# A change to a kernel

A Trainium2 kernel in raw Bass. Each change is traced through the code before it is run; then its result is given, and at the end why.

## The inputs

From the reference program:

~~~python
kernel_name = 'mk_lm_tower_d1_tok_ids512_r4_62af30'
~~~

The reference program's inputs, by name, type and shape:

~~~text
x: int32 [8, 512]
L0_tok_W: float32 [128, 50257]
L0_attn_P: float32 [8, 128, 128]
L0_attn_Q: float32 [8, 128, 128]
L0_attn_gamma: float32 [128]
L0_attn_beta: float32 [128]
L0_attn_W1: float32 [256, 128]
L0_attn_b1: float32 [256]
L0_attn_W2: float32 [128, 256]
L0_attn_b2: float32 [128]
L0_attn_Wp: float32 [128, 128]
L0_attn_bp: float32 [128]
L0_ffn_gate_w: float32 [64, 128]
L0_ffn_w1: float32 [64, 128, 64]
L0_ffn_w3: float32 [64, 128, 64]
L0_ffn_w2: float32 [64, 64, 128]
L0_ffn_sw1: float32 [128, 128]
L0_ffn_sw3: float32 [128, 128]
L0_ffn_sw2: float32 [128, 128]
~~~

## The kernel

This version passes the check below. Parts that the changes do not touch are left out, as marked.

~~~python
from contextlib import ExitStack
import concourse.bass as bass
from concourse import mybir
from concourse.alu_op_type import AluOpType as ALU
ACT = mybir.ActivationFunctionType
AXES = mybir.AxisListType
F32 = mybir.dt.float32
F32R = mybir.dt.float32r
BF16 = mybir.dt.bfloat16
I32 = mybir.dt.int32
U32 = mybir.dt.uint32
P = 128
TOP_K = 2
CAP = 256
ROUTE_SCALE = 2.5
LN_EPS = 1e-5
PADDING_IDX = 0
# ... lines 18 to 47 stand in the diff
    TILES = NB * C
    H = qT.shape[1]
    E = gateT.shape[1]
    EH = ew2.shape[1]
    PAIRS = E // 2
# ... lines 53 to 59 stand in the diff
    xbuf_v = xbuf.rearrange("(q e p r) d -> q p e (r d)", e=2, p=P, r=2)
    ybuf_v = ybuf.rearrange("(q e p r) d -> q p e (r d)", e=2, p=P, r=2)
    ZW = 1024
    PLACES = 4
    xbuf_z = xbuf.rearrange("(z p r) d -> z p (r d)", p=P, r=ZW // D)
    NZ = SLOTS * D // (P * ZW)
    ctx = ExitStack()
    with ctx:
        def sb(name, shape, dt=F32):
            return ctx.enter_context(nc.sbuf_tensor(name, shape, dt))
        def sem(name):
            return ctx.enter_context(nc.semaphore(name))
# ... lines 72 to 94 left out
        stats1, mv1 = sb("stats1", [P, C, 6]), sb("mv1", [P, C, 2])
        var1, rstd1, shift1 = sb("var1", [P, C]), sb("rstd1", [P, C]), sb("shift1", [P, C])
        xn = sb("xn", [P, C, D])
        x_hi, x_lo = sb("x_hi", [P, C, D], F32R), sb("x_lo", [P, C, D], F32R)
        xt_hi, xt_lo = sb("xt_hi", [P, S], F32R), sb("xt_lo", [P, S], F32R)
# ... lines 100 to 102 left out
        qz_hi, qz_lo = sb("qz_hi", [P, H, S], F32R), sb("qz_lo", [P, H, S], F32R)
# ... lines 104 to 108 left out
        z0 = sb("z0", [P, C, D])
        zt = sb("zt", [P, S])
        m1 = sb("m1", [P, 2, S])
# ... lines 112 to 118 stand in the diff
        index2 = sb("index2", [P, TOP_K, C])
        chosen = sb("chosen", [P, TOP_K, C, E])
        chosen_pos = sb("chosen_pos", [P, TOP_K, C, E])
        either = sb("either", [P, C, E], BF16)
        seen, seen_new = sb("seen", [P, E], BF16), sb("seen_new", [P, E])
# ... lines 124 to 128 left out
        slot_out = sb("slot_out", [P, TOP_K * C], I32)
# ... lines 130 to 141 left out
        banks = [ctx.enter_context(nc.psum_tensor(f"bank{k}", [P, S], F32)) for k in range(8)]
# ... lines 143 to 151 left out
        p_hi_made, p_lo_made = sem("p_hi_made"), sem("p_lo_made")
# ... lines 153 to 159 left out
        ln1_stats, ln1_mean, ln1_var = sem("ln1_stats"), sem("ln1_mean"), sem("ln1_var")
        ln1_rstd, ln1_shift, xn_ready = sem("ln1_rstd"), sem("ln1_shift"), sem("xn_ready")
        x_hi_ready, x_split = sem("x_hi_ready"), sem("x_split")
        xt_ready = sem("xt_ready")
        front_full, front_hi, front_free = sem("front_full"), sem("front_hi"), sem("front_free")
        state_step, state_hi, state_split = sem("state_step"), sem("state_hi"), sem("state_split")
        masked = sem("scores_masked")
        full = {n: sem(f"{n}_full") for n in BACK}
        free = {n: sem(f"{n}_free") for n in BACK}
# ... lines 169 to 171 left out
        ln3_rstd, ln3_shift, xf_ready = sem("ln3_rstd"), sem("ln3_shift"), sem("xf_ready")
        top_found, index_found, index_float = sem("top_found"), sem("index_found"), sem("index_float")
# ... lines 174 to 180 stand in the diff
        w13_landed = [sem(f"w13_landed{k}") for k in range(PLACES)]
        w2_landed = [sem(f"w2_landed{k}") for k in range(PLACES)]
# ... lines 183 to 192 left out
        def wait(eng, s, value):
            if not (isinstance(value, int) and value <= 0):
                eng.wait_ge(s, value)
        def carried(eng):
            eng.sem_inc(wait_carried, 1)
# ... lines 198 to 200 left out
        def _(sp):
# ... lines 202 to 240 left out
        def _(pool):
# ... lines 242 to 254 left out
            def gather(i, c):
                if c == 0:
                    wait(pool, emb_landed, i * (16 * C))
                    pool.tensor_copy(ids_now[:], ids_sb[:, tile_slice(i)]).then_inc(ids_copied, 1)
                    pool.wait_ge(ids_copied, i + 1)
                    wait(pool, emb_masked, i * C)
                    carried(pool)
                pool.indirect_dma_start(
                    out=gathered[:, c, :], out_offset=None, in_=embed,
                    in_offset=bass.IndirectOffsetOnAxis(ap=ids_now[:, c:c + 1], axis=0)).then_inc(emb_landed, 16)
            def inverse_deviation(out_ap, var, var_ready, ready, n):
                pool.wait_ge(var_ready, n)
                pool.tensor_tensor(out_ap[:], var[:], minus_half[:], ALU.pow).then_inc(ready, 1)
            def begin_stream(i):
                pool.wait_ge(emb_masked, i * C + C)
                pool.tensor_tensor(stream[:, tile_slice(i), :], emb[:],
                                   bp_sb[:].unsqueeze(1).broadcast_to([P, C, D]), ALU.add).then_inc(stream_begun, 1)
            def x_low(i):
                pool.wait_ge(x_hi_ready, i + 1)
                pool.tensor_tensor(x_lo[:], xn[:], x_hi[:].bitcast(F32), ALU.subtract).then_inc(x_split, 1)
            def state_low(i):
# ... lines 276 to 313 stand in the diff
            inverse_deviation(rstd1, var1, ln1_var, ln1_rstd, 1)
# ... lines 315 to 328 stand in the diff
                pool.wait_ge(slot_copied, i + 1)
                carried(pool)
                for m in range(TOP_K * C):
                    pool.indirect_dma_start(
                        out=y_got[k][:, m, :], out_offset=None, in_=ybuf,
                        in_offset=bass.IndirectOffsetOnAxis(ap=slot_now[k][:, m:m + 1], axis=0)).then_inc(y_landed[k], 16)
# ... lines 335 to 343 left out
        def _(act):
            act.preload_act_table(ACT.Sigmoid)
            def embed_in(i):
                act.wait_ge(emb_landed, i * (16 * C) + 16 * C)
                wait(act, xn_ready, i * C)
                wait(act, stream_begun, i)
                for c in range(C):
                    act.activation(emb[:, c, :], gathered[:, c, :], ACT.Copy,
                                   scale=not_pad[:, bass.ds(i * C + c, 1)]).then_inc(emb_masked, 1)
            def normalise(i):
                act.wait_ge(ln1_shift, i + 1)
                wait(act, x_split, i)
                for c in range(C):
# ... lines 357 to 368 stand in the diff
                wait(act, free["Y"], i)
                act.copy(xt[:], banks[front_bank("T1")][:]).then_inc(xt_ready, 1)
            def ln_mid_apply(n):
                act.wait_ge(ln2_shift, n)
                for c in range(C):
                    op = act.activation(z0[:, c, :], banks[back_bank("T2")][:, c * D:(c + 1) * D], ACT.Identity,
                                        scale=rstd2[:, c:c + 1], bias=shift2[:, c:c + 1])
                op.then_inc(free["T2"], 1)
            def gamma_beta(n):
                act.wait_ge(full["T3"], n)
                act.activation(zt[:], banks[back_bank("T3")][:], ACT.Identity, bias=beta_sb[:], scale=gamma_sb[:]).then_inc(free["T3"], 1)
            def relu(n, j):
                name = "W1a" if j == 0 else "W1b"
                act.wait_ge(full[name], n)
# ... lines 383 to 393 stand in the diff
            def gate_sigmoid(n):
                act.wait_ge(full["G"], n)
                act.activation(scores[:], banks[back_bank("G")][:, 0:C * E].rearrange("p (c e) -> p c e", e=E),
                               ACT.Sigmoid).then_inc(free["G"], 1)
            def shared_sigmoid(n):
# ... lines 399 to 415 stand in the diff
                            if behind:
                                gamma_beta(i)
# ... lines 418 to 444 stand in the diff
            batch(0, True, False)
            act.wait_ge(w_small, 16 * SMALL)
            with act.Fori(1, NB - 1) as i:
                batch(i, True, True)
            batch(NB - 1, False, True)
            ln_mid_apply(NB)
            gamma_beta(NB)
            relu(NB, 0)
            relu(NB, 1)
            ln_last_apply(NB, NB - 1)
# ... lines 455 to 460 stand in the diff
                act.activation(silu[k % 2][EH:P, :], banks[2 + k][0:EH, :], ACT.Silu).then_inc(silu_ready, 1)
            def y_out(q, k):
                act.wait_ge(y_full, q + 1)
                wait(act, y_stored[k], q * (16 // PLACES) - k * (16 // PLACES))
                act.activation(y_sb[k][:].rearrange("p e n -> p (e n)"), banks[6 + k % 2][:], ACT.Copy).then_inc(y_ready, 1)
            def y_store(q, k):
                act.wait_ge(y_ready, q + 1)
                act.dma_start(ybuf_v[bass.ds(q, 1)].rearrange("q p e n -> p (q e) n"), y_sb[k][:]).then_inc(y_stored[k], 16)
# ... lines 469 to 483 left out
            y_store(PAIRS - 1, PLACES - 1)
        @block.vector
# ... lines 486 to 494 stand in the diff
                for c in range(C):
                    dve.bn_stats(stats[:, c, :], source[:, c, :]).then_inc(s_stats, 1)
                dve.wait_ge(s_stats, n * C)
                carried(dve)
# ... lines 499 to 502 left out
            def shift(out_ap, mv, rstd, rstd_ready, ready, n):
                dve.wait_ge(rstd_ready, n)
                dve.scalar_tensor_tensor(out_ap[:], mv[:, :, 0], -1.0, rstd[:], ALU.mult, ALU.mult).then_inc(ready, 1)
            def ln_first(i):
                dve.wait_ge(emb_masked, i * C + C)
# ... lines 508 to 520 stand in the diff
                dve.tensor_tensor(state[:, 1, :], state[:, 0, :], b[:, D:2 * D], ALU.add).then_inc(state_step, 1)
                dve.wait_ge(state_step, i * 3 + 2)
                dve.tensor_tensor(state[:, 2, :], state[:, 1, :], b[:, 2 * D:3 * D], ALU.add).then_inc(state_step, 1)
                dve.wait_ge(state_step, i * 3 + 3)
                dve.sem_inc(front_free, 1)
            def residual(n):
                dve.wait_ge(full["Y"], n)
                dve.wait_ge(xt_ready, n)
                dve.tensor_tensor(vt[:], banks[back_bank("Y")][:], xt[:], ALU.add).then_inc(free["Y"], 1)
            def ln_mid(n):
                dve.wait_ge(full["T2"], n)
                v = banks[back_bank("T2")][:].rearrange("p (c d) -> p c d", d=D)
                mean_var(stats2, mv2, var2, v, ln2_stats, ln2_mean, ln2_var, n)
            def mlp_out(n):
                dve.wait_ge(full["W2"], n)
                dve.scalar_tensor_tensor(z2t[:], banks[back_bank("W2")][:], b2_sb[:], zt[:], ALU.add, ALU.add).then_inc(free["W2"], 1)
            def attn_out(n, i):
                dve.wait_ge(full["WP"], n)
                dve.wait_ge(stream_begun, n)
                h = stream[:, tile_slice(i), :]
                dve.tensor_tensor(h, banks[back_bank("WP")][:].rearrange("p (c d) -> p c d", d=D), h, ALU.add).then_inc(free["WP"], 1)
            def ln_last(n, i):
                dve.wait_ge(free["WP"], n)
                carried(dve)
                for c in range(C):
                    dve.bn_stats(stats3[:, c, :], stream[:, bass.ds(i * C + c, 1), :].rearrange("p a d -> p (a d)")).then_inc(ln3_stats, 1)
                dve.wait_ge(ln3_stats, n * C)
                carried(dve)
                for c in range(C):
                    dve.bn_aggr(mv3[:, c, :], stats3[:, c, :]).then_inc(ln3_mean, 1)
                dve.wait_ge(ln3_mean, n * C)
                dve.tensor_scalar(var3[:], mv3[:, :, 1], LN_EPS, None, ALU.add).then_inc(ln3_var, 1)
            def choose(n):
                dve.wait_ge(free["G"], n)
                carried(dve)
                for c in range(C):
                    dve.max(top8[:, c, :], scores[:, c, :]).then_inc(top_found, 1)
                dve.wait_ge(top_found, n * C)
                carried(dve)
                for c in range(C):
# ... lines 561 to 566 stand in the diff
                                  ALU.is_equal).then_inc(chosen_made, 1)
# ... lines 568 to 576 stand in the diff
                dve.sem_inc(free["C"], 1)
                dve.tensor_reduce(seen_new[:], either[:].rearrange("p c e -> p e c"), AXES.X, ALU.add).then_inc(seen_sum, 1)
                dve.wait_ge(pos_made, n * 3 - 1)
# ... lines 580 to 585 stand in the diff
                dve.wait_ge(kept_made, n * 2)
                dve.scalar_tensor_tensor(slot_f[:], index2[:], float(CAP), pos_in[:], ALU.mult, ALU.add).then_inc(slot_made, 1)
                dve.tensor_scalar(slot_drop[:], kept[:], -float(DROPPED), float(DROPPED), ALU.mult, ALU.add).then_inc(slot_made, 1)
                dve.wait_ge(slot_made, n * 2)
                dve.tensor_tensor(slot_out[:].rearrange("p (k c) -> p k c", c=C), slot_f[:], slot_drop[:], ALU.add).then_inc(slots_ready, 1)
                dve.tensor_copy(pair_slot[:, bass.ds(i, 1), :].rearrange("p b (k c) -> p (b k) c", c=C), slot_f[:])
                tops = top8[:, :, 0:TOP_K].rearrange("p c k -> p k c")
# ... lines 593 to 598 left out
                dve.tensor_tensor(weight[:], tops, top_inv[:].unsqueeze(1).broadcast_to([P, TOP_K, C]), ALU.mult).then_inc(weight_step, 1)
# ... lines 600 to 602 left out
            def shared_gate(n):
                dve.wait_ge(sig_ready, n)
                dve.tensor_tensor(gated[:], banks[back_bank("S1")][:], sig[:], ALU.mult).then_inc(free["S1"], 1)
                dve.wait_ge(free["S1"], n)
                dve.wait_ge(full["S3"], n)
                dve.tensor_tensor(hs[:], banks[back_bank("S3")][:], gated[:], ALU.mult).then_inc(free["S3"], 1)
            def shared_add(n, i):
# ... lines 610 to 675 stand in the diff
                wait(dve, gu_full, q - 1)
                dve.tensor_copy(rows_t[k % 2], banks[k % 2][:].rearrange("p (m s) -> p m s", s=P)).then_inc(rows_t_ready, 1)
            def hidden_of(q, k):
                dve.wait_ge(silu_ready, q + 1)
                wait(dve, y_full, q - 1)
                dve.tensor_tensor(hidden[k % 2][EH:P, :], banks[2 + k][EH:P, :], silu[k % 2][EH:P, :], ALU.mult).then_inc(hidden_ready, 1)
# ... lines 682 to 713 left out
        def _(pe):
            def product(out_ap, pairs, start=True, stop=True):
                last = None
                for n, (ah, al, bh, bl) in enumerate(pairs):
                    pe.matmul(out_ap, ah, bh, start=start and n == 0, stop=False)
                    pe.matmul(out_ap, ah, bl, start=False, stop=False)
# ... lines 720 to 731 stand in the diff
                    op = pe.transpose(dst[:, c * P:(c + 1) * P], src(c), identity[:])
                return op
            def t1(i):
                b = front_slot(i, "T1")
                pe.wait_ge(xn_ready, i * C + C)
                transposes(b, lambda c: xn[:, c, :]).then_inc(front_full, 1)
            def qz(i, h):
                b = front_slot(i, f"Q{h}")
                product(b[:], [(q_hi[:, h, :], q_lo[:, h, :], xt_hi[:], xt_lo[:])]).then_inc(front_full, 1)
            def outer(i):
# ... lines 742 to 745 left out
                op.then_inc(front_full, 1)
            def score(i, k):
                c, g = k // 2, k % 2
                b = front_slot(i, f"SC{k}")
                at = (slice(None), slice(HG * g, HG * g + HG), slice(c * P, (c + 1) * P))
                xs = slice(c * P, (c + 1) * P)
                product(b[:].rearrange("p (a b) -> p a b", b=P),
                        [(xt_hi[:, xs], xt_lo[:, xs], qz_hi[at], qz_lo[at])]).then_inc(front_full, 1)
            def weighted(i, k):
                c, g = k // 2, k % 2
                b = front_slot(i, f"U{k}")
                at = (slice(None), slice(HG * g, HG * g + HG), slice(c * P, (c + 1) * P))
                pe.wait_ge(masked, i * GROUPS + k + 1)
                pairs = [(x_hi[:, c, :], x_lo[:, c, :], sc_hi[:, k % 4], sc_lo[:, k % 4])]
                if c:
                    if k == 2:
                        pe.wait_ge(state_split, i + 1)
                    pairs.append((st_hi[:, c - 1, :], st_lo[:, c - 1, :], qz_hi[at], qz_lo[at]))
# ... lines 764 to 770 stand in the diff
                pe.wait_ge(free["Y"], n)
                transposes(b, lambda c: vt[:, c * P:(c + 1) * P]).then_inc(full["T2"], 1)
            def t3(n):
                b = back_slot(n, "T3")
                pe.wait_ge(free["T2"], n)
                transposes(b, lambda c: z0[:, c, :]).then_inc(full["T3"], 1)
            def mlp_in(n):
                pe.wait_ge(free["T3"], n)
# ... lines 779 to 781 left out
            def mlp_down(n):
                b = back_slot(n, "W2")
                pe.wait_ge(free["W1b"], n)
                pe.matmul(b[:], w2_sb[:, 0, :], m1[:, 0, :], start=True, stop=False)
                pe.matmul(b[:], w2_sb[:, 1, :], m1[:, 1, :], start=False, stop=True).then_inc(full["W2"], 1)
            def project(n):
# ... lines 788 to 791 left out
                op.then_inc(full["WP"], 1)
            def t4(n):
                b = back_slot(n, "T4")
                pe.wait_ge(xf_ready, n)
                transposes(b, lambda c: xf[:, c, :]).then_inc(full["T4"], 1)
            def gate(n):
                b = back_slot(n, "G")
                pe.wait_ge(free["T4"], n)
                for c in range(C):
                    op = pe.matmul(b[:, c * E:(c + 1) * E], xft[:, c * P:(c + 1) * P], gate_sb[:], start=True, stop=True)
                op.then_inc(full["G"], 1)
            def shared_in(n):
                for name, w in (("S1", sw1_sb), ("S3", sw3_sb)):
# ... lines 805 to 811 stand in the diff
                for c in range(C):
                    for before in range(c):
                        pe.matmul(b[:, c * E:(c + 1) * E], ones[:], either[:, before, :], start=False, stop=False)
                op = pe.matmul(b[:, 0:C * E], ones[:], seen[:].unsqueeze(1).broadcast_to([P, C, E]), start=False, stop=True)
# ... lines 816 to 843 stand in the diff
                for k in range(2, GROUPS):
                    score(i, k)
                    if behind:
                        if k == 2:
                            mlp_in(i)
                        if k == 3:
# ... lines 850 to 883 stand in the diff
                wait(pe, rows_t_ready, q - 1)
                for m in range(4):
                    op = pe.transpose(banks[k % 2][:, m * P:(m + 1) * P],
                                      rows[k][:, m // 2, (m % 2) * D:(m % 2 + 1) * D], identity[:])
                op.then_inc(rows_t_full, 1)
            def gate_up(q, k):
                pe.wait_ge(rows_t_ready, q + 1)
                pe.wait_ge(w13_landed[k], q * (16 // PLACES) - k * (16 // PLACES) + 16)
                wait(pe, hidden_ready, q - (PLACES - 1))
# ... lines 893 to 896 left out
            def down(q, k):
                pe.wait_ge(hidden_ready, q + 1)
                pe.wait_ge(w2_landed[k], q * (16 // PLACES) - k * (16 // PLACES) + 16)
                wait(pe, y_ready, q - 1)
                for m in range(4):
                    op = pe.matmul(banks[6 + k % 2][:, m * D:(m + 1) * D], hidden[k % 2][EH:P, m * P:(m + 1) * P],
                                   w2e[k][EH:P, m // 2, :], start=True, stop=True)
                op.then_inc(y_full, 1)
            def expert_step(p, k):
                if not (isinstance(p, int) and p + 3 >= PAIRS):
                    rows_in(p + 3, (k + 3) % PLACES)
# ... lines 908 to 914 stand in the diff
            gate_up(1, 1)
            for p in range(PLACES):
                expert_step(p, p)
            with pe.Fori(1, PAIRS // PLACES - 1) as g:
# ... lines 919 to 922 left out
def kernel(**inputs):
# ... lines 924 to 929 left out
    e, _, eh = a["L0_ffn_w1"].shape
# ... lines 931 to 962 left out
~~~

## The check

Each version is built for the chip and then run in the instruction-level simulator with its race detector on. The run must end, and the outputs must be finite and agree with the reference within bounds. A version can fail by a data race, a semaphore race, a deadlock, NaN or inf, wrong values, a read of memory that it has not written, or a refusal by the build. The simulator fills memory that was never written with NaN and refuses most reads of bytes that still belong to an earlier tile.

## Change 1, to the kernel above

~~~diff
--- before.py
+++ after.py
@@ -18,30 +18,35 @@
 DROPPED = 1 << 20
 HEADS = 8
 GROUPS = 8
-FRONT = ["T1"] + [f"Q{_h}" for _h in range(HEADS)] + ["SC0", "X", "SC1"]
+FRONT = [f"Q{_h}" for _h in range(HEADS)] + ["SC0", "X", "SC1"]
 for _k in range(GROUPS - 2):
     FRONT += [f"SC{_k + 2}", f"U{_k}"]
-FRONT += ["U6", "U7"]
-BACK = ["Y", "T2", "T3", "W1a", "W1b", "W2", "WP", "T4", "G", "S1", "S3", "C", "SW2"]
+FRONT += ["U6", "T1", "U7"]
 NF = len(FRONT)
 FRONT_BANKS = 5
-BACK_BANKS = 3
 def front_bank(name):
     return FRONT.index(name) % FRONT_BANKS
-def front_before(name):
+def front_count(i, name):
+    if name == "T1":
+        return 1 if isinstance(i, int) and i == 0 else (i - 1) * NF + (FRONT.index("T1") + 2)
+    return i * NF + (FRONT.index(name) + 2 - (name == "U7" and isinstance(i, int) and i == LAST_BATCH))
+def front_before(i, name):
+    if name == "T1":
+        i = i - 1
     at = FRONT.index(name)
     if at >= FRONT_BANKS:
-        return at - FRONT_BANKS + 1
+        return i * NF + (at - FRONT_BANKS + 2)
     last = max(k for k in range(NF) if k % FRONT_BANKS == at)
-    return last + 1 - NF
+    return i * NF + (last + 2 - NF)
+LAST_BATCH = 7
+BACK = {
+    "Y": (0, "G", -1), "W1b": (0, "Y", 0), "WP": (0, "W1b", 0), "G": (0, "WP", 0),
+    "SW2": (1, "S3", 0), "T3": (1, "SW2", -1), "C": (1, "T3", 1), "T4": (1, "C", -1), "S3": (1, "T4", 0),
+    "T2": (2, "S1", -1), "W1a": (2, "T2", 0), "W2": (2, "W1a", 0), "S1": (2, "W2", 0),
+}
+LAST_C_BANK = 4
 def back_bank(name):
-    return FRONT_BANKS + BACK.index(name) % BACK_BANKS
-def back_before(name):
-    at = BACK.index(name)
-    if at >= BACK_BANKS:
-        return BACK[at - BACK_BANKS], False
-    last = max(k for k in range(len(BACK)) if k % BACK_BANKS == at)
-    return BACK[last], True
+    return FRONT_BANKS + BACK[name][0]
 def tower(nc, ids, embed, pT, qT, gamma, beta, w1T, b1, w2T, b2, wpT, bp, gateT, ew13, ew2, sw1, sw3, sw2, out):
     NB, S, D = out.shape
     C = S // P
@@ -53,7 +58,7 @@
     SLOTS = E * CAP
     HG = H // 2
     SCORE_SCALE = 1.0 / (H * float(D) ** 0.5)
-    assert D == P and C == 4 and H == HEADS and H * C // HG == GROUPS and CAP == 2 * P and EH == P // 2
+    assert NB == LAST_BATCH + 1 and D == P and C == 4 and H == HEADS and H * C // HG == GROUPS and CAP == 2 * P and EH == P // 2
     out_v = out.rearrange("b (c p) d -> b p c d", p=P)
     xbuf = nc.dram_tensor("expert_rows_in", (SLOTS, D), F32, kind="Internal").ap()
     ybuf = nc.dram_tensor("expert_rows_out", (SLOTS, D), F32, kind="Internal").ap()
@@ -112,7 +117,7 @@
         z2t = sb("z2t", [P, S])
         stats3, mv3 = sb("stats3", [P, C, 6]), sb("mv3", [P, C, 2])
         var3, rstd3, shift3 = sb("var3", [P, C]), sb("rstd3", [P, C]), sb("shift3", [P, C])
-        xf = sb("xf", [P, C, D])
+        xf, xf_send = sb("xf", [P, C, D]), sb("xf_send", [P, C, D])
         xft = sb("xft", [P, S])
         scores = sb("scores", [P, C, E])
         top8, index8 = sb("top8", [P, C, 8]), sb("index8", [P, C, 8], U32)
@@ -174,7 +179,7 @@
         chosen_made, either_made = sem("chosen_made"), sem("either_made")
         seen_sum, seen_made = sem("seen_sum"), sem("seen_made")
         pos_made, kept_made, slot_made = sem("pos_made"), sem("kept_made"), sem("slot_made")
-        slots_ready, rows_sent = sem("slots_ready"), sem("rows_sent")
+        slots_ready, send_ready, rows_sent = sem("slots_ready"), sem("send_ready"), sem("rows_sent")
         weight_step, weight_ready = sem("weight_step"), sem("weight_ready")
         sig_ready, gated_ready = sem("sig_ready"), sem("gated_ready")
         rows_landed = [sem(f"rows_landed{k}") for k in range(PLACES)]
@@ -276,38 +281,43 @@
                 pool.wait_ge(state_hi, i + 1)
                 pool.tensor_tensor(st_lo[:], state[:], st_hi[:].bitcast(F32), ALU.subtract).then_inc(state_split, 1)
             def mask(i, k):
-                pool.wait_ge(front_free, i * NF + FRONT.index(f"SC{k}") + 1)
+                pool.wait_ge(front_free, front_count(i, f"SC{k}"))
                 carried(pool)
                 pool.affine_select(out=sc_hi[:, k % 4], in_=sc_hi[:, k % 4].bitcast(F32), compare_op=ALU.is_ge,
                                    fill=0.0, base=0, pattern=[[0, HG], [1, P]], channel_multiplier=-1)
                 pool.affine_select(out=sc_lo[:, k % 4], in_=sc_lo[:, k % 4].bitcast(F32), compare_op=ALU.is_ge,
                                    fill=0.0, base=0, pattern=[[0, HG], [1, P]], channel_multiplier=-1).then_inc(masked, 1)
-            def dispatch(n):
-                pool.wait_ge(slots_ready, n)
-                carried(pool)
-                for m in range(TOP_K * C):
-                    pool.indirect_dma_start(
-                        out=xbuf, out_offset=bass.IndirectOffsetOnAxis(ap=slot_out[:, m:m + 1], axis=0),
-                        in_=xf[:, m % C, :], in_offset=None,
-                        bounds_check=SLOTS - 1, oob_is_err=False).then_inc(rows_sent, 16)
-            def batch(i, more, behind):
+            def dispatch(n, m):
+                if m == 0:
+                    pool.wait_ge(send_ready, n)
+                    pool.wait_ge(slots_ready, n)
+                    carried(pool)
+                pool.indirect_dma_start(
+                    out=xbuf, out_offset=bass.IndirectOffsetOnAxis(ap=slot_out[:, m:m + 1], axis=0),
+                    in_=xf_send[:, m % C, :], in_offset=None,
+                    bounds_check=SLOTS - 1, oob_is_err=False).then_inc(rows_sent, 16)
+            def batch(i, more, behind, routed):
+                if more:
+                    for c in range(C):
+                        gather(i + 1, c)
                 if behind:
                     inverse_deviation(rstd2, var2, ln2_var, ln2_rstd, i)
                 for k in range(GROUPS):
                     mask(i, k)
                     if k == 1:
                         state_low(i)
-                    if k < C and more:
-                        gather(i + 1, k)
+                    if k == 3 and more:
+                        inverse_deviation(rstd1, var1, ln1_var, ln1_rstd, i + 2)
                     if k == 4 and behind:
                         inverse_deviation(rstd3, var3, ln3_var, ln3_rstd, i)
-                    if k == 6 and more:
-                        inverse_deviation(rstd1, var1, ln1_var, ln1_rstd, i + 2)
+                    if k >= 3 and routed:
+                        dispatch(i - 1, k - 3)
                 if more:
                     begin_stream(i + 1)
                     x_low(i + 1)
-                if behind:
-                    dispatch(i)
+                if routed:
+                    for m in range(5, TOP_K * C):
+                        dispatch(i - 1, m)
             pool.wait_ge(w_ids, 16)
             for c in range(C):
                 gather(0, c)
@@ -315,14 +325,18 @@
             pool.wait_ge(w_bp, 16)
             begin_stream(0)
             x_low(0)
-            batch(0, True, False)
+            batch(0, True, False, False)
+            batch(1, True, True, False)
             pool.wait_ge(zero_filled, 16 * NZ)
-            with pool.Fori(1, NB - 1) as i:
-                batch(i, True, True)
-            batch(NB - 1, False, True)
+            with pool.Fori(2, NB - 1) as i:
+                batch(i, True, True, True)
+            batch(NB - 1, False, True, True)
             inverse_deviation(rstd2, var2, ln2_var, ln2_rstd, NB)
+            for m in range(TOP_K * C):
+                dispatch(NB - 1, m)
             inverse_deviation(rstd3, var3, ln3_var, ln3_rstd, NB)
-            dispatch(NB)
+            for m in range(TOP_K * C):
+                dispatch(NB, m)
             def fetch(i, k):
                 wait(pool, tiles_done, i - 1)
                 pool.tensor_copy(slot_now[k][:], pair_slot[:, bass.ds(i, 1), :].rearrange("p b m -> p (b m)")).then_inc(slot_copied, 1)
@@ -357,12 +371,13 @@
                     act.activation(xn[:, c, :], emb[:, c, :], ACT.Identity, scale=rstd1[:, c:c + 1],
                                    bias=shift1[:, c:c + 1]).then_inc(xn_ready, 1)
             def x_high(i):
-                wait(act, front_full, i * NF)
+                if not isinstance(i, int) or i > 0:
+                    act.wait_ge(front_full, front_count(i - 1, "U7"))
                 act.wait_ge(xn_ready, i * C + C)
                 act.copy(x_hi[:], xn[:]).then_inc(x_hi_ready, 1)
             def leading(i, name, dst, scale=1.0):
                 b = banks[front_bank(name)]
-                act.wait_ge(front_full, i * NF + FRONT.index(name) + 1)
+                act.wait_ge(front_full, front_count(i, name))
                 src = b[:] if len(dst.shape) == 2 else b[:].rearrange("p (a b) -> p a b", b=P)
                 act.activation(dst, src, ACT.Copy, scale=scale).then_inc(front_hi, 1)
             def keep_xt(i):
@@ -383,11 +398,15 @@
                 act.activation(m1[:, j, :], banks[back_bank(name)][:], ACT.Relu, bias=b1_sb[:, j:j + 1]).then_inc(free[name], 1)
             def ln_last_apply(n, i):
                 act.wait_ge(ln3_shift, n)
-                wait(act, rows_sent, (n - 1) * (16 * TOP_K * C))
+                wait(act, send_ready, n - 1)
                 for c in range(C):
                     op = act.activation(xf[:, c, :], stream[:, bass.ds(i * C + c, 1), :].rearrange("p a d -> p (a d)"),
                                         ACT.Identity, scale=rstd3[:, c:c + 1], bias=shift3[:, c:c + 1])
                 op.then_inc(xf_ready, 1)
+            def send_copy(n):
+                act.wait_ge(xf_ready, n)
+                wait(act, rows_sent, (n - 1) * (16 * TOP_K * C))
+                act.copy(xf_send[:], xf[:]).then_inc(send_ready, 1)
             def copy_xft(n):
                 act.wait_ge(full["T4"], n)
                 act.activation(xft[:], banks[back_bank("T4")][:], ACT.Copy).then_inc(free["T4"], 1)
@@ -399,17 +418,19 @@
                 act.wait_ge(full["S1"], n)
                 act.activation(sig[:], banks[back_bank("S1")][:], ACT.Sigmoid).then_inc(sig_ready, 1)
             def batch(i, more, behind):
-                leading(i, "T1", xt_hi[:])
-                leading(i, "Q0", qz_hi[:, 0, :], SCORE_SCALE)
-                keep_xt(i)
-                for name in FRONT[FRONT.index("Q1"):]:
+                for name in FRONT:
                     k = int(name[-1]) if name != "X" else 0
-                    if name.startswith("Q"):
+                    if name == "T1":
+                        if more:
+                            leading(i + 1, "T1", xt_hi[:])
+                    elif name.startswith("Q"):
                         leading(i, name, qz_hi[:, k, :], SCORE_SCALE)
-                        if name == "Q5" and behind:
-                            ln_mid_apply(i)
+                        if name == "Q0":
+                            keep_xt(i)
                     elif name.startswith("SC"):
                         leading(i, name, sc_hi[:, k % 4])
+                        if name == "SC0" and behind:
+                            ln_mid_apply(i)
                         if name == "SC1":
                             act.wait_ge(state_step, i * 3 + 3)
                             act.copy(st_hi[:], state[:]).then_inc(state_hi, 1)
@@ -418,27 +439,30 @@
                         if name == "SC2" and behind:
                             relu(i, 0)
                             relu(i, 1)
-                        if name == "SC5" and more:
+                        if name == "SC3" and more:
                             embed_in(i + 1)
                         if name == "SC6" and behind:
                             ln_last_apply(i, i - 1)
-                        if name == "SC7" and behind:
-                            copy_xft(i)
                     elif name.startswith("U"):
                         c, g = k // 2, k % 2
                         leading(i, name, ut_hi[:, HG * g:HG * g + HG, c * P:(c + 1) * P])
+                        if name == "U4" and more:
+                            normalise(i + 1)
                         if name == "U5" and behind:
+                            copy_xft(i)
+                        if name == "U7" and behind:
                             gate_sigmoid(i)
                             shared_sigmoid(i)
-                        if name == "U6" and more:
-                            normalise(i + 1)
                 if more:
                     x_high(i + 1)
+                if behind:
+                    send_copy(i)
             act.wait_ge(pad_made, 1)
             embed_in(0)
             act.wait_ge(w_q, 16)
             act.copy(q_hi[:], raw_q[:]).then_inc(q_hi_made, 1)
             normalise(0)
+            leading(0, "T1", xt_hi[:])
             x_high(0)
             act.wait_ge(w_p, 16)
             act.copy(p_hi[:], raw_p[:]).then_inc(p_hi_made, 1)
@@ -455,6 +479,7 @@
             copy_xft(NB)
             gate_sigmoid(NB)
             shared_sigmoid(NB)
+            send_copy(NB)
             def silu_of(q, k):
                 act.wait_ge(gu_full, q + 1)
                 wait(act, hidden_ready, q - 1)
@@ -486,9 +511,6 @@
         def _(dve):
             dve.wait_ge(w_ids, 16)
             dve.tensor_scalar(not_pad[:], ids_sb[:], float(PADDING_IDX), None, ALU.not_equal).then_inc(pad_made, 1)
-            for name in BACK:
-                if name in [back_before(x)[0] for x in BACK if back_before(x)[1]]:
-                    dve.sem_inc(free[name], 1)
             dve.sem_inc(seen_made, 1)
             def mean_var(stats, mv, var, source, s_stats, s_mean, s_var, n):
                 carried(dve)
@@ -508,13 +530,18 @@
                 mean_var(stats1, mv1, var1, emb, ln1_stats, ln1_mean, ln1_var, i + 1)
             def rest(i, name, hi, lo, scale=1.0):
                 b = banks[front_bank(name)]
-                at = FRONT.index(name)
-                dve.wait_ge(front_hi, i * (NF - 1) + (at + 1 if at < FRONT.index("X") else at))
+                count = front_count(i, name)
+                after_x = FRONT.index(name) > FRONT.index("X")
+                if name == "T1":
+                    count = count - i if isinstance(i, int) else (i - 1) * (NF - 1) + (FRONT.index("T1") + 1)
+                else:
+                    count = i * (NF - 1) + (count - i * NF if isinstance(i, int) else FRONT.index(name) + 2) - after_x
+                dve.wait_ge(front_hi, count)
                 src = b[:] if len(hi.shape) == 2 else b[:].rearrange("p (a b) -> p a b", b=P)
                 dve.scalar_tensor_tensor(lo, src, scale, hi.bitcast(F32), ALU.mult, ALU.subtract).then_inc(front_free, 1)
             def states(i):
                 b = banks[front_bank("X")]
-                dve.wait_ge(front_full, i * NF + FRONT.index("X") + 1)
+                dve.wait_ge(front_full, front_count(i, "X"))
                 wait(dve, state_split, i)
                 dve.tensor_copy(state[:, 0, :], b[:, 0:D]).then_inc(state_step, 1)
                 dve.wait_ge(state_step, i * 3 + 1)
@@ -561,6 +588,7 @@
                     dve.max_index(index8[:, c, :], top8[:, c, :], scores[:, c, :]).then_inc(index_found, 1)
                 dve.wait_ge(index_found, n * C)
                 dve.tensor_copy(index2[:], index8[:, :, 0:TOP_K].rearrange("p c k -> p k c")).then_inc(index_float, 1)
+            def choose_either(n):
                 dve.wait_ge(index_float, n)
                 dve.tensor_tensor(chosen[:], index2[:].unsqueeze(3).broadcast_to([P, TOP_K, C, E]),
                                   expert_iota[:].unsqueeze(1).unsqueeze(1).broadcast_to([P, TOP_K, C, E]),
@@ -568,9 +596,9 @@
                 dve.wait_ge(chosen_made, n)
                 dve.tensor_tensor(either[:], chosen[:, 0], chosen[:, 1], ALU.add).then_inc(either_made, 1)
                 dve.wait_ge(either_made, n)
-            def route(n, i):
+            def route(n):
                 dve.wait_ge(full["C"], n)
-                before = banks[back_bank("C")][:, 0:C * E].rearrange("p (c e) -> p c e", e=E)
+                before = banks[LAST_C_BANK if n is NB else back_bank("C")][:, 0:C * E].rearrange("p (c e) -> p c e", e=E)
                 for k in range(TOP_K):
                     op = dve.tensor_tensor(chosen_pos[:, k], before, chosen[:, k], ALU.mult)
                     op.then_inc(pos_made, 1)
@@ -580,6 +608,7 @@
                 dve.tensor_reduce(pos[:], chosen_pos[:], AXES.X, ALU.add).then_inc(pos_made, 1)
                 dve.wait_ge(seen_sum, n)
                 dve.tensor_tensor(seen[:], seen[:], seen_new[:], ALU.add).then_inc(seen_made, 1)
+            def slots(n, i):
                 dve.wait_ge(pos_made, n * 3)
                 dve.tensor_scalar(kept[:], pos[:], float(CAP), None, ALU.is_lt).then_inc(kept_made, 1)
                 dve.tensor_scalar(pos_in[:], pos[:], float(CAP - 1), None, ALU.min).then_inc(kept_made, 1)
@@ -610,66 +639,81 @@
                 dve.wait_ge(full["SW2"], n)
                 h = stream[:, tile_slice(i), :]
                 dve.tensor_tensor(h, banks[back_bank("SW2")][:].rearrange("p (c d) -> p c d", d=D), h, ALU.add).then_inc(free["SW2"], 1)
-            def batch(i, more, behind):
-                rest(i, "T1", xt_hi[:], xt_lo[:])
-                if behind:
-                    residual(i)
-                for name in FRONT[FRONT.index("Q0"):]:
+            def batch(i, more, behind, routed):
+                for name in FRONT:
                     k = int(name[-1]) if name != "X" else 0
-                    if name.startswith("Q"):
+                    if name == "T1":
+                        if more:
+                            rest(i + 1, "T1", xt_hi[:], xt_lo[:])
+                    elif name.startswith("Q"):
                         rest(i, name, qz_hi[:, k, :], qz_lo[:, k, :], SCORE_SCALE)
+                        if name == "Q1" and routed:
+                            shared_add(i - 1, i - 2)
                         if name == "Q2" and behind:
                             ln_mid(i)
-                        if name == "Q5" and behind:
+                        if name == "Q7" and behind:
                             shift(shift2, mv2, rstd2, ln2_rstd, ln2_shift, i)
                     elif name == "X":
                         states(i)
+                        if routed:
+                            choose_either(i - 1)
                     elif name.startswith("SC"):
                         rest(i, name, sc_hi[:, k % 4], sc_lo[:, k % 4])
-                        if name == "SC3" and behind:
-                            mlp_out(i)
-                        if name == "SC4" and behind:
-                            attn_out(i, i - 1)
-                            ln_last(i, i - 1)
-                        if name == "SC6" and behind:
-                            shift(shift3, mv3, rstd3, ln3_rstd, ln3_shift, i)
+                        if name == "SC3":
+                            if behind:
+                                mlp_out(i)
+                            if routed:
+                                route(i - 1)
+                        if name == "SC4":
+                            if behind:
+                                attn_out(i, i - 1)
+                                ln_last(i, i - 1)
+                            if more:
+                                ln_first(i + 1)
+                        if name == "SC5" and routed:
+                            slots(i - 1, i - 2)
+                        if name == "SC6":
+                            if behind:
+                                shift(shift3, mv3, rstd3, ln3_rstd, ln3_shift, i)
+                            if more:
+                                shift(shift1, mv1, rstd1, ln1_rstd, ln1_shift, i + 2)
                     else:
                         c, g = k // 2, k % 2
                         at = (slice(None), slice(HG * g, HG * g + HG), slice(c * P, (c + 1) * P))
                         rest(i, name, ut_hi[at], ut_lo[at])
-                        if name == "U4" and more:
-                            ln_first(i + 1)
-                        if name == "U5":
-                            if more:
-                                shift(shift1, mv1, rstd1, ln1_rstd, ln1_shift, i + 2)
-                            if behind:
-                                choose(i)
-                                shared_gate(i)
                 if behind:
-                    route(i, i - 1)
-                    shared_add(i, i - 1)
+                    shared_gate(i)
+                    choose(i)
+                residual(i + 1)
             ln_first(0)
             shift(shift1, mv1, rstd1, ln1_rstd, ln1_shift, 1)
             dve.wait_ge(q_hi_made, 1)
             dve.tensor_tensor(q_lo[:], raw_q[:], q_hi[:].bitcast(F32), ALU.subtract).then_inc(q_lo_made, 1)
+            rest(0, "T1", xt_hi[:], xt_lo[:])
             dve.wait_ge(p_hi_made, 1)
             dve.tensor_tensor(p_lo[:], raw_p[:], p_hi[:].bitcast(F32), ALU.subtract).then_inc(p_lo_made, 1)
-            batch(0, True, False)
+            batch(0, True, False, False)
             dve.wait_ge(w_small, 16 * SMALL)
             dve.wait_ge(const_made, 6)
-            with dve.Fori(1, NB - 1) as i:
-                batch(i, True, True)
-            batch(NB - 1, False, True)
-            residual(NB)
+            batch(1, True, True, False)
+            with dve.Fori(2, NB - 1) as i:
+                batch(i, True, True, True)
+            batch(NB - 1, False, True, True)
             ln_mid(NB)
+            shared_add(NB - 1, NB - 2)
             shift(shift2, mv2, rstd2, ln2_rstd, ln2_shift, NB)
+            choose_either(NB - 1)
+            route(NB - 1)
+            slots(NB - 1, NB - 2)
             mlp_out(NB)
             attn_out(NB, NB - 1)
             ln_last(NB, NB - 1)
             shift(shift3, mv3, rstd3, ln3_rstd, ln3_shift, NB)
             choose(NB)
+            choose_either(NB)
+            route(NB)
+            slots(NB, NB - 1)
             shared_gate(NB)
-            route(NB, NB - 1)
             shared_add(NB, NB - 1)
             def rows_out(q, k):
                 dve.wait_ge(rows_t_full, q + 1)
@@ -720,12 +764,11 @@
                     last = pe.matmul(out_ap, al, bh, start=False, stop=stop and n == len(pairs) - 1)
                 return last
             def front_slot(i, name):
-                value = i * NF + front_before(name)
-                wait(pe, front_free, value)
+                wait(pe, front_free, front_before(i, name))
                 return banks[front_bank(name)]
             def back_slot(n, name):
-                before, _ = back_before(name)
-                pe.wait_ge(free[before], n)
+                _, before, further = BACK[name]
+                wait(pe, free[before], n + further)
                 return banks[back_bank(name)]
             def transposes(dst, src):
                 for c in range(C):
@@ -764,7 +807,7 @@
                 product(b[:].rearrange("p (a b) -> p a b", b=P), pairs).then_inc(front_full, 1)
             def y_product(n):
                 b = back_slot(n, "Y")
-                pe.wait_ge(front_free, n * NF)
+                pe.wait_ge(front_free, front_count(n - 1, "U7"))
                 product(b[:], [(p_hi[:, h, :], p_lo[:, h, :], ut_hi[:, h, :], ut_lo[:, h, :]) for h in range(H)]).then_inc(full["Y"], 1)
             def t2(n):
                 b = back_slot(n, "T2")
@@ -805,7 +848,10 @@
                     b = back_slot(n, name)
                     pe.matmul(b[:], w[:], xft[:], start=True, stop=True).then_inc(full[name], 1)
             def counts(n):
-                b = back_slot(n, "C")
+                if n is NB:
+                    b = banks[LAST_C_BANK]
+                else:
+                    b = back_slot(n, "C")
                 pe.wait_ge(either_made, n)
                 pe.wait_ge(seen_made, n)
                 pe.matmul(b[:, 0:C * E], upper[:], either[:], start=True, stop=False)
@@ -816,28 +862,24 @@
                 op.then_inc(full["C"], 1)
             def shared_out(n):
                 b = back_slot(n, "SW2")
-                pe.wait_ge(free["S3"], n + 1)
+                pe.wait_ge(free["S3"], n)
                 for c in range(C):
                     op = pe.matmul(b[:, c * D:(c + 1) * D], hs[:, c * P:(c + 1) * P], sw2_sb[:], start=True, stop=True)
                 op.then_inc(full["SW2"], 1)
-            def batch(i, behind):
-                t1(i)
-                if behind:
-                    y_product(i)
-                pe.wait_ge(front_free, i * NF + 1)
+            def batch(i, more, behind, routed):
+                pe.wait_ge(front_free, front_count(i, "T1"))
                 for h in range(H):
-                    if h == 3:
-                        if FRONT_BANKS != 5:
-                            raise ValueError("the bank of T1 is that of Q4")
-                        if behind:
-                            t2(i)
-                    if h == 4:
+                    if h == 2 and routed:
+                        shared_out(i - 1)
+                    if h == 3 and behind:
+                        t2(i)
+                    if front_bank(f"Q{h}") == front_bank("T1"):
                         pe.wait_ge(xt_ready, i + 1)
                     qz(i, h)
-                pe.wait_ge(front_free, i * NF + FRONT.index("Q3") + 1)
+                pe.wait_ge(front_free, front_count(i, f"Q{HG - 1}"))
                 score(i, 0)
                 outer(i)
-                pe.wait_ge(front_free, i * NF + FRONT.index("Q7") + 1)
+                pe.wait_ge(front_free, front_count(i, f"Q{H - 1}"))
                 score(i, 1)
                 if behind:
                     t3(i)
@@ -850,34 +892,40 @@
                             mlp_down(i)
                         if k == 4:
                             project(i)
-                        if k == 7:
-                            t4(i)
                     weighted(i, k - 2)
+                    if k == 2 and routed:
+                        counts(i - 1)
+                if behind:
+                    t4(i)
+                weighted(i, GROUPS - 2)
+                if more:
+                    t1(i + 1)
                 if behind:
                     gate(i)
                     shared_in(i)
-                weighted(i, GROUPS - 2)
                 weighted(i, GROUPS - 1)
-                if behind:
-                    counts(i)
-                    shared_out(i)
+                y_product(i + 1)
             pe.wait_ge(const_made, 6)
+            t1(0)
             pe.wait_ge(q_lo_made, 1)
-            batch(0, False)
+            pe.wait_ge(p_lo_made, 1)
+            batch(0, True, False, False)
             pe.wait_ge(w_small, 16 * SMALL)
-            pe.wait_ge(p_lo_made, 1)
-            with pe.Fori(1, NB) as i:
-                batch(i, True)
-            y_product(NB)
+            batch(1, True, True, False)
+            with pe.Fori(2, NB - 1) as i:
+                batch(i, True, True, True)
+            batch(NB - 1, False, True, True)
+            shared_out(NB - 1)
             t2(NB)
             t3(NB)
             mlp_in(NB)
+            counts(NB - 1)
             mlp_down(NB)
             project(NB)
             t4(NB)
             gate(NB)
+            counts(NB)
             shared_in(NB)
-            counts(NB)
             shared_out(NB)
             def rows_in(q, k):
                 pe.wait_ge(rows_landed[k], q * (16 // PLACES) - k * (16 // PLACES) + 16)
@@ -908,7 +956,8 @@
                 if not (isinstance(p, int) and p + 2 >= PAIRS):
                     gate_up(p + 2, (k + 2) % PLACES)
                 down(p, k)
-            pe.wait_ge(free["SW2"], NB + 1)
+            pe.wait_ge(free["SW2"], NB)
+            pe.wait_ge(free["C"], NB)
             for q in range(3):
                 rows_in(q, q)
             gate_up(0, 0)
~~~

### Trace

**1. Hunks, in order.**
- FRONT: `T1` moves next to last and NF stays 26. `front_count` is new and `front_before` is rewritten. BACK becomes a table over banks 5 to 7. `LAST_C_BANK = 4`.
- The assert pins NB to 8.
- Adds buffer `xf_send` and semaphore `send_ready`.
- Pool: gathers come first, `dispatch(n, m)` is split and runs one batch late, and the rstd1 step moves to k==3.
- ACT: `T1` of batch i+1 is drained in batch i, `send_copy` is new, and several calls move.
- DVE: the initial `free` increments go. `choose`, `choose_either`, `route` and `slots` are split. `residual(i+1)` ends a batch.
- PE: `t1(i+1)`, `y_product(i+1)`, `counts(i-1)` and `shared_out(i-1)` move. The last C uses bank 4.

**2. Front counts.** Positions: Q0..Q7 0-7, SC0 8, X 9, SC1 10, SC6 19, U4 20, U5 22, U6 23, T1 24, U7 25. The real sequence is T1(0)=1, Q0(0)=2, T1(1)=26, U7(0)=27, Q0(1)=28.
- `front_count`: T1(i) gives (i-1)*26+26, so T1(1)=26. U7(0) gives 27 and Q0(1) gives 28. U7(7) gives 182+26=208, since there is no T1(8). All match.
- `front_hi` omits X, so a batch adds 25. T1(i): integer 26i-i=25i, register (i-1)*25+25=25i. U7(7): 175+25=200=8*25. Right.

**3. Front bank reuse.**
- Q0 (bank 0) waits i*26+1, which is U7(i-1). Q4 (bank 4) waits i*26, which is T1(i).
- T1(i+1) waits i*26+21, which is SC6(i) in bank 4. U7 waits i*26+22, which is U4.
- T1(0) computes -5 and `wait` skips it. Q4(0) gets 0 although T1(0) uses its bank, but `pe.wait_ge(front_free, front_count(i, "T1"))` demands 1 first.
- ACT's `keep_xt` also reads bank 4. PE's `xt_ready, i + 1` stands before Q4. DVE's read of T1 precedes Q0 through that same front_free wait, so the two readers do not meet there.

**4. Can T1(i+1) overwrite `xt_hi` while scores of batch i read it?** ACT writes after front_full for T1(i+1). PE issues it after SC7, and the Trainium skill's TensorE page says MATMULs complete in program order. `xt_lo` follows through front_hi. The `xn` read waits `xn_ready, i * C + C`, given by `normalise(i + 1)` at U4.

**5. Back banks.**
- Bank 5: Y(i) → W1b → WP → G(i) → Y(i+1). `y_product(i+1)` waits G ≥ i; `gate_sigmoid` at U7 supplies it, and PE has issued U7 already.
- Bank 7: T2(i) waits S1 ≥ i-1, then W1a, W2, S1.
- Bank 6, batch 2: SW2(1) waits S3≥1, T3(2) waits SW2≥1, C(1) waits T3≥2, T4(2) waits C≥1, S3(2) waits T4≥2. The execution order is the same.
- Batch 1 has no SW2(0) or C(0), and those waits are 0.
- The removed initial increments covered SW2, S3 and C. Visible users drop accordingly: S3 n+1 to n, final SW2 NB+1 to NB. Users in omitted lines cannot be checked.

**6. Does Pool deadlock at k==3?** Pool does mask(3), then waits ln1_var i+2, then slots_ready i-1.
- ln1_var comes from `ln_first(i+1)` at DVE's SC4, after `embed_in` at ACT's SC3, whose gathers Pool issued at batch start.
- DVE's SC4 also waits WP. PE reaches project after SC4, with W2 freed by `mlp_out` at SC3.
- `slots(i-1)` is after SC5. PE reaches SC5 through U2, needing masked for mask(2), already done. U3 needs mask(3), also done. U4 needs mask(4), after Pool resumes. No cycle.
- DVE's SC6 then waits rstd3 and rstd1, both issued before Pool needs anything from SC6.

**7. DVE waits early in a batch.**
- At Q1, `shared_add(i-1)` wants SW2; PE issues it after Q1, once `shared_gate(i-1)` has made hs.
- At Q2, `ln_mid` wants T2, issued before Q3.
- At SC3, `route(i-1)` wants C(i-1), issued after U0 with either from X and T3(i) freed by `gamma_beta`. These close.

**8. Batch end.** ACT's `x_high(i+1)` precedes `send_copy(i)`, which waits rows_sent (i-1)*128. Pool's remaining dispatches follow `x_low(i+1)`, needing only x_hi_ready. The order works. For i=7, 6*128 comes from dispatch(6) in that batch.

**9. Is `slot_out` or `xf_send` overwritten under a DMA?** `send_copy(n)` waits all of dispatch(n-1) before rewriting xf_send. `slots(i-1)` rewrites slot_out at SC5 of batch i. Dispatch(i-2) was awaited by `send_copy(i-1)` on ACT, and DVE's Q0 of batch i needs a later front_hi from ACT. So the reads are finished. `xf` is rewritten after the previous copy (`send_ready, n - 1`) and after T4, awaited by `copy_xft`.

**10. DVE state kept a batch longer.** index2 and top8 from `choose(i-1)` are read by `slots(i-1)` at SC5 of batch i; `choose(i)` comes at its end. PE's reads of either(i-2) ended before `route(i-2)`, which waited full C, and the reduce in `route(i-2)` reads it last and is awaited through seen_sum. `seen_made` begins at 1, so counts(n) gets n-1 updates. `choose_either` keeps its index_float wait and `slots` its pos_made wait. `hs` is rewritten by `shared_gate(i)` only after `shared_add(i-1)` awaited SW2.

**11. y and ut.** `y_product(i+1)` waits U7's front_free. U0(i+1) rewrites ut only after a later PE product. `vt` is rewritten by `residual(i+1)` after `ln_mid(i)` saw T2. `xt` is rewritten after free Y ≥ i. PE now waits p_lo_made before batch 0; DVE needs only t1(0), issued earlier.

**12. Epilogue.**
- DVE: ln_mid(8), shared_add(7), shift2, choose_either(7), route(7). PE: shared_out(7), t2, t3, mlp_in, counts(7). They meet in order; free T3 is 8.
- Is bank 4 free for counts(8)? Its last tenant is SC6(7), and `y_product(8)` waited front_free 208. `route` selects the same bank by `n is NB`.
- `gate_up` uses banks 2 to 5, so bank 4 returns; `pe.wait_ge(free["SW2"], NB)` guards that, since `shared_add(8)` follows `route(8)` on DVE. Bank 5's G(8) is covered by SW2 ≥ 8, since `choose(8)` precedes `shared_add(8)`.
- Pool's dispatch(8) waits send_ready 8 and slots_ready 8. All eight batches are sent.

**13. Space and legality.** `xf_send` adds 2048 bytes per partition. The total cannot be formed from printed lines. The ACT copy is SBUF to SBUF and legal.

**14. Weighing.** No cycle, uncovered reuse or miscount appears. The riskiest new access is counts(8) in bank 4, closed by the U7 front_free wait before it and the free SW2 wait after it. Remaining doubt lies in omitted users of `free` and in space. The forecast is that the version passes.

Verdict before the run: it passes the check (chance of passing: 85 in 100).

### Result

The version failed with a data race.

~~~text
RaceCondition: Single-core race (core 0)
WRITE(slot_out) without proper synchronization with prior op READ(slot_out) that updates rows_sent to 784, but this WRITE only waited on rows_sent >= 768.
Prior Instruction I-573 :  PL DMACopy out=[dt.float32@expert_rows_in_set:[[128, 16384], [1, 128]]] in=[dt.float32@xf_send_set:[[512, 128], [1, 128]], dt.int32@slot_out_set:[[8, 128], [1, 1]], R[Pool_val_16383_571]] queue=qPoolDynamic mode=Copy oob_is_err=False cce_op=AluOpType.bypass single_packet=False ant_dge_precooked=False  update:S[rows_sent]+=16
Current Instruction I-2145 : DVE TensorTensor wait:S[slot_made]>=16 out=[dt.int32@slot_out_set:[[8, 128], [1, 8]]] in=[dt.float32@slot_f_set:[[8, 128], [1, 8]], dt.float32@slot_drop_set:[[8, 128], [1, 8]]] op=AluOpType.add  update:S[slots_ready]++1
~~~

## Trying a fix

The prior read is a Pool `dispatch` DMA taking its slots from `slot_out`; the current write is DVE's in `slots(8, 7)`, since `slot_made` is 16. Each dispatch adds 8 * 16 = 128 to `rows_sent`, so 784 is the first DMA of `dispatch(7)`. Loop batches are covered: `send_copy(i-1)` waits (i-2) * 128 before `slots(i-1)`. The epilogue calls `slots(NB, NB - 1)` ahead of `send_copy(NB)`, so only the 768 awaited by `send_copy(7)` reaches DVE. The old wait for (n-1) * 128 stood in `ln_last_apply`; the change made it `send_ready` and moved the count into the later copy. `slots(n)` must itself see (n-1) * 128, here 896. A wait inside it covers every call without giving up `xf_send`, whose own overwrite remains guarded.

~~~diff
--- before.py
+++ after.py
@@ -616,4 +616,5 @@
                 dve.scalar_tensor_tensor(slot_f[:], index2[:], float(CAP), pos_in[:], ALU.mult, ALU.add).then_inc(slot_made, 1)
                 dve.tensor_scalar(slot_drop[:], kept[:], -float(DROPPED), float(DROPPED), ALU.mult, ALU.add).then_inc(slot_made, 1)
+                wait(dve, rows_sent, (n - 1) * (16 * TOP_K * C))
                 dve.wait_ge(slot_made, n * 2)
                 dve.tensor_tensor(slot_out[:].rearrange("p (k c) -> p k c", c=C), slot_f[:], slot_drop[:], ALU.add).then_inc(slots_ready, 1)
~~~

The write now follows all reads through `dispatch(n-1)`. `dispatch(n)` still waits `slots_ready` n, so its increments come after this wait. Pool issues `dispatch(7)` before the `rstd3` step that DVE needs before `slots(8)`, so no cycle arises. No buffer or count is added. The remaining risk is a second fault in the epilogue or the expert part, which the race stopped the check from reaching. Chance of passing: 86 in 100.

The patched version passed the check.

The run confirms that waiting for 896 before the `slot_out` write in `slots(8, 7)` removes the race, and no second fault showed; the patched version was not run on a chip. It cures the fault. In the loop the wait adds no new order, so one before `slots(NB, NB - 1)` would also do. Given up: `slot_out` can no longer be rewritten while dispatch(7) is in flight.

## Why change 1 failed

The rule comes from the message: a compute engine's write must be ordered after the completion of the DMA that reads its bytes, here by its own engine's wait or through another engine that has waited; the Trainium skill's DMA page likewise leaves the completion semaphore as the ordering. Before the change the wait in `ln_last_apply` gated xf, and through it T4, G and `choose`, and so this write. Whether the early write does harm on a chip is unclear (not run).

The trace in hindsight. Step 9 went wrong. It asked about `slot_out` and answered with "`slots(i-1)` rewrites slot_out at SC5 of batch i", an argument for the loop alone. There it holds.

slots(7) in the epilogue also holds: C(7) follows T3(8), hence `ln_mid_apply(NB)`, which ACT issues after `send_copy(7)`. For slots(8) no later batch exists.

Step 12 walked the epilogue and checked the order of its products, banks 4 and 5 and that "All eight batches are sent", but not `slot_out`. The printed lines showed `send_copy(NB)` after `shared_sigmoid(NB)` on ACT, and `slots(NB, NB - 1)` on DVE with no wait on `send_ready` or `rows_sent` before it; the needed count could be formed.

Step 14's "No cycle, uncovered reuse or miscount appears" falls with it, as to uncovered reuse. The patched version passed with the bank and count arithmetic of steps 2 and 3 unchanged.

To carry over. When a software-pipelining change moves a DMA completion wait to another instruction, list every buffer the old wait protected, offset tables included. Then find, for the peeled last iterations separately from the loop, the wait for the full count that comes before each rewrite.
